# A change to a kernel

A Trainium2 kernel in raw Bass. Each change is traced through the code before it is run; then its result is given, and at the end why.

## The inputs

From the reference program:

~~~python
kernel_name = 'mk_dlrm_tower_d1_rec_r8_87b1d5'
~~~

The reference program's inputs, by name, type and shape:

~~~text
dense_ctx: float32 [512, 16]
ids: int32 [512, 40]
tbl_0: float32 [12500, 64]
tbl_1: float32 [1250, 64]
tbl_2: float32 [1000, 64]
tbl_3: float32 [1000, 64]
tbl_4: float32 [1250, 64]
tbl_5: float32 [1000, 64]
tbl_6: float32 [1000, 64]
tbl_7: float32 [12500, 64]
tbl_8: float32 [1000, 64]
tbl_9: float32 [125000, 64]
tbl_10: float32 [1250, 64]
tbl_11: float32 [1250, 64]
tbl_12: float32 [1000, 64]
tbl_13: float32 [1250, 64]
tbl_14: float32 [1250, 64]
tbl_15: float32 [125000, 64]
tbl_16: float32 [12500, 64]
tbl_17: float32 [12500, 64]
tbl_18: float32 [125000, 64]
tbl_19: float32 [12500, 64]
tbl_20: float32 [1000, 64]
tbl_21: float32 [1250, 64]
tbl_22: float32 [1250, 64]
tbl_23: float32 [1000, 64]
tbl_24: float32 [1250, 64]
tbl_25: float32 [1000, 64]
tbl_26: float32 [12500, 64]
tbl_27: float32 [1250, 64]
tbl_28: float32 [1000, 64]
tbl_29: float32 [12500, 64]
tbl_30: float32 [1250, 64]
tbl_31: float32 [1000, 64]
tbl_32: float32 [1250, 64]
tbl_33: float32 [1250, 64]
tbl_34: float32 [1000, 64]
tbl_35: float32 [1000, 64]
tbl_36: float32 [1000, 64]
tbl_37: float32 [1250, 64]
tbl_38: float32 [1250, 64]
tbl_39: float32 [1250, 64]
W_top1: float32 [796, 512]
b_top1: float32 [512]
W_top2: float32 [512, 256]
b_top2: float32 [256]
W_top3: float32 [256, 1]
L0_rec_W: float32 [780, 64, 64]
~~~

## The kernel

This version passes the check below.

~~~python
from contextlib import ExitStack
import numpy as np
import concourse.bass as bass
from concourse import mybir
F32 = mybir.dt.float32
I32 = mybir.dt.int32
ALU = mybir.AluOpType
ACT = mybir.ActivationFunctionType
P = 128
BATCH = 512
BT = BATCH // P
FIELDS = 40
DIM = 64
HALF = DIM // 2
DENSE = 16
PAIRS = FIELDS * (FIELDS - 1) // 2
KP = FIELDS // 2
QUADS = FIELDS // 4
H1, H2 = 512, 256
BLOCKS = 4
PER_CHUNK = 16
FETCHED_AT = (0, 16)
LOOKED_UP = 2
CODE_RING = 7
G_RING = 4
E_RING = 6
W_RING = 12
P_RING = 8
STEPS = 3
LAG = 7
AHEAD = 1
GATHER_LEAD = 12
PARAMS_AT = 12
def pair(i, j):
    return i * FIELDS - i * (i + 1) // 2 + j - i - 1
def plan_groups():
    groups = []
    for k in reversed(range(KP)):
        groups += [(k, M) for M in range(k // 2 + 1, QUADS)]
        if k % 2 == 0:
            groups.append((k, None))
    first = [(KP - 4, None), (KP - 2, None)]
    return first + [g for g in groups if g not in first]
GROUPS = plan_groups()
NG = len(GROUPS)
NU = NG // 2
CHUNKS = -(-NG // PER_CHUNK)
LAST_ROWS = 2 * (NG - PER_CHUNK * (CHUNKS - 1))
DENSE_AT = 32 * (BLOCKS - 1) + LAST_ROWS
ADDED = [n for n, (_, M) in enumerate(GROUPS) if M is not None and n >= 20 and n // 2 % 2 == 1]
def arrival(k):
    return KP - 1 - k
def pairs_of(n):
    k, M = GROUPS[n]
    return [[k, k], [k, k]] if M is not None else [[k + 1, k], [k, k]]
def first_group(u):
    return next((n for n, (k, _) in enumerate(GROUPS) if arrival(k) >= u), NG)
def last_group(u):
    return max(n for n in range(NG) for ks in pairs_of(n) for k in ks if arrival(k) == u)
SPLIT_FIRST = (0, 2, 3, 1)
FIRST = len(SPLIT_FIRST)
def place(u):
    return SPLIT_FIRST.index(u) if u < FIRST else u
def slot_of(k):
    return arrival(k) % E_RING
def order():
    u = 0
    for n in range(NG):
        while u < KP and first_group(u) - AHEAD <= n:
            yield "fields", u
            u += 1
        yield "group", n
def table_split(rows):
    used = max(d for d in range(1, P + 1) if rows % d == 0)
    return used, rows // used
def tower_kernel(nc, w_units, ids, ids_by_field, tables, dense, w1, b1, w2, b2, w3, out):
    with ExitStack() as ctx:
        def sb(name, shape, dt=F32):
            return ctx.enter_context(nc.sbuf_tensor(name, shape, dt))
        def ps(name, shape, dt=F32):
            return ctx.enter_context(nc.psum_tensor(name, shape, dt))
        def sem(name):
            return ctx.enter_context(nc.semaphore(name))
        ids_sb = sb("ids_sb", [P, FIELDS * BT], I32)
        ident = sb("ident", [P, P])
        looked_up = [2 * (KP - 1 - u) + f for u in range(LOOKED_UP) for f in range(2)]
        splits = {f: table_split(tables[f].shape[0]) for f in looked_up}
        first_row = sb("first_row", [P, len(looked_up)], I32)
        first_row_f = sb("first_row_f", [P, len(looked_up)])
        halves = sb("halves", [P, 62])
        quads = sb("quads", [P, 60])
        rows = sb("rows", [P, G_RING, BT, 2 * DIM])
        E = sb("E", [P, E_RING, BATCH])
        E4 = sb("E4", [P, QUADS, 2, BATCH])
        w_sb = sb("w_sb", [P, W_RING, BLOCKS * P])
        prod = sb("prod", [P, P_RING, 2, 2, BATCH])
        scratch = prod[:].rearrange("p a s b n -> p (a s b n)")
        small, at = {}, 0
        for f in looked_up:
            used, c = splits[f]
            small[f] = scratch[0:used, at:at + c * DIM].rearrange("p (c n) -> p c n", c=c)
            at += c * DIM
        ids_wide = scratch[:, at:at + len(looked_up) * BATCH].bitcast(I32).rearrange(
            "p (f n) -> p f n", f=len(looked_up))
        at += len(looked_up) * BATCH
        codes = scratch[:, at:at + CODE_RING * BATCH].rearrange(
            "p (c n) -> p c n", c=CODE_RING)
        z = sb("z", [P, CHUNKS, BATCH])
        w1_sb = sb("w1_sb", [P, CHUNKS, H1])
        w2_sb = sb("w2_sb", [P, H1 // P, H2])
        w3_sb = sb("w3_sb", [P, H2 // P])
        b1_sb = sb("b1_sb", [P, H1 // P])
        b2_sb = sb("b2_sb", [P, H2 // P])
        y_sb = sb("y_sb", [1, BATCH])
        h1 = E[:, 0:H1 // P, :]
        h2 = E[:, H1 // P:H1 // P + H2 // P, :]
        ps_t = ps("ps_t", [P, STEPS, 2, BATCH])
        ps_e = ps("ps_e", [P, BATCH])
        ps_z = ps("ps_z", [P, BATCH])
        free = [(2 * NG + s) % STEPS for s in range(STEPS)]
        h1_bank = [ps_e[:], ps_t[:, free[0], 0, :], ps_t[:, free[0], 1, :], ps_t[:, free[1], 0, :]]
        h2_bank = [ps_t[:, free[1], 1, :], ps_t[:, free[2], 0, :]]
        y_bank = ps_t[:, free[2], 1, :]
        e_bank = [ps_e[:], ps_t[:, STEPS - 1, 0, :], ps_t[:, STEPS - 1, 1, :]] + [ps_e[:]] * (KP - 3)
        ids_loaded = sem("ids_loaded")
        params_loaded = sem("params_loaded")
        wide_loaded = [sem(f"wide_loaded{u}") for u in range(LOOKED_UP)]
        small_loaded = {f: sem(f"small_loaded{f}") for f in looked_up}
        first_row_ready = sem("first_row_ready")
        first_row_cast = sem("first_row_cast")
        code_ready = sem("code_ready")
        code_used = sem("code_used")
        ident_zeroed = sem("ident_zeroed")
        ident_ready = sem("ident_ready")
        sums_zeroed = sem("sums_zeroed")
        sums_ready = sem("sums_ready")
        rows_loaded = [sem(f"rows_loaded{i}") for i in range(G_RING)]
        transposed = sem("transposed")
        e_copied = sem("e_copied")
        e4_placed = [sem(f"e4_placed{u}") for u in range(KP)]
        w_loaded = [sem(f"w_loaded{i}") for i in range(W_RING)]
        step_done = sem("step_done")
        product_ready = sem("product_ready")
        halves_added = sem("halves_added")
        two_reduced = sem("two_reduced")
        z_copied = sem("z_copied")
        z_tail_copied = sem("z_tail_copied")
        h1_summed = sem("h1_summed")
        h1_ready = sem("h1_ready")
        h2_summed = sem("h2_summed")
        h2_ready = sem("h2_ready")
        y_summed = sem("y_summed")
        y_ready = sem("y_ready")
        stored = sem("stored")
        code_list = [[(f, c) for c in range(max(splits[f][1] for f in looked_up[2 * u:2 * u + 2]))
                      for f in looked_up[2 * u:2 * u + 2] if c < splits[f][1]] for u in range(LOOKED_UP)]
        def wait_rows(eng, u):
            g = u - LOOKED_UP
            eng.wait_ge(rows_loaded[g % G_RING], 16 * 2 * BT * (g // G_RING + 1))
        block = ctx.enter_context(nc.Block())
        @block.sync
        def _(sp):
            sp.dma_start(ids_sb[:], ids).then_inc(ids_loaded, 16)
            for u in range(LOOKED_UP):
                sp.dma_start(ids_wide[:, 2 * u:2 * u + 2, :], ids_by_field[None, looked_up[2 * u]:looked_up[2 * u] + 2, :].
                             to_broadcast([P, 2, BATCH])).then_inc(wide_loaded[u], 16)
                for f in looked_up[2 * u:2 * u + 2]:
                    sp.dma_start(small[f], tables[f].rearrange("(p c) n -> p c n", p=splits[f][0])).then_inc(
                        small_loaded[f], 16)
            def load_params():
                for c in range(CHUNKS):
                    sp.dma_start(w1_sb[:, c, :], w1[c]).then_inc(params_loaded, 16)
                sp.dma_start(z[DENSE_AT:DENSE_AT + DENSE, CHUNKS - 1, :], dense).then_inc(params_loaded, 16)
                sp.dma_start(w2_sb[:], w2).then_inc(params_loaded, 16)
                sp.dma_start(w3_sb[:], w3).then_inc(params_loaded, 16)
                sp.dma_start(b1_sb[:], b1).then_inc(params_loaded, 16)
                sp.dma_start(b2_sb[:], b2).then_inc(params_loaded, 16)
            def load_weights(m):
                if m >= W_RING:
                    sp.wait_ge(step_done, 4 * (m - W_RING) + 4)
                sp.dma_start(w_sb[:, m % W_RING, :], w_units[m]).then_inc(w_loaded[m % W_RING], 16)
            for m in range(W_RING):
                load_weights(m)
            for kind, at in order():
                if kind == "fields":
                    if at == PARAMS_AT:
                        load_params()
                elif at % 2 == 1 and at // 2 + W_RING < NU:
                    load_weights(at // 2 + W_RING)
            sp.wait_ge(y_ready, 1)
            sp.dma_start(out, y_sb[:]).then_inc(stored, 16)
            sp.wait_ge(stored, 16)
        @block.gpsimd
        def _(pool):
            pool.memset(ident[:], 0.0).then_inc(ident_zeroed, 1)
            pool.wait_ge(ident_zeroed, 1)
            pool.affine_select(out=ident[:], in_=ident[:], compare_op=ALU.not_equal, fill=1.0, base=0,
                               pattern=[[-1, P]], channel_multiplier=1).then_inc(ident_ready, 1)
            for i, f in enumerate(looked_up):
                pool.iota(first_row[:, i:i + 1], pattern=[[0, 1]], base=0,
                          channel_multiplier=splits[f][1]).then_inc(first_row_ready, 1)
            pool.wait_ge(ids_loaded, 16)
            def gather(u):
                k = KP - 1 - u
                g = u - LOOKED_UP
                if g >= G_RING:
                    pool.wait_ge(transposed, g - G_RING + 1)
                for f in range(2):
                    for b in range(BT):
                        col = (2 * k + f) * BT + b
                        pool.indirect_dma_start(
                            rows[:, g % G_RING, b, f * DIM:(f + 1) * DIM], None, tables[2 * k + f],
                            bass.IndirectOffsetOnAxis(ap=ids_sb[:, col:col + 1], axis=0),
                        ).then_inc(rows_loaded[g % G_RING], 16)
            def add_halves(n):
                pool.wait_ge(product_ready, 2 * n + 2)
                pool.tensor_tensor(prod[:, n % P_RING, 0, :, :], prod[:, n % P_RING, 0, :, :],
                                   prod[:, n % P_RING, 1, :, :], ALU.add).then_inc(halves_added, 1)
            u = LOOKED_UP
            for n in range(NG):
                while u < KP and first_group(u) <= n + GATHER_LEAD:
                    gather(u)
                    u += 1
                if n in ADDED:
                    add_halves(n)
        @block.scalar
        def _(act):
            def copy_fields(u):
                k = KP - 1 - u
                if u < LOOKED_UP:
                    act.wait_ge(code_used, sum(len(codes_of) for codes_of in code_list[:u + 1]))
                else:
                    act.wait_ge(transposed, u - LOOKED_UP + 1)
                if u >= E_RING:
                    act.wait_ge(product_ready, 2 * last_group(u - E_RING) + 2)
                    act.wait_ge(e4_placed[u - E_RING], 64)
                act.activation(E[:, slot_of(k), :], e_bank[u], ACT.Copy).then_inc(e_copied, 1)
                if k < 2:
                    return
                act.wait_ge(e_copied, place(u) + 1)
                for f in range(2):
                    for h in range(2):
                        to, of = (2 * (k % 2) + f) * HALF, f * DIM + h * HALF
                        act.dma_start(E4[to:to + HALF, k // 2, h, :], E[of:of + HALF, slot_of(k), :]).then_inc(
                            e4_placed[u], 16)
            def copy_z(c):
                act.wait_ge(two_reduced, PER_CHUNK // 2 * (c + 1))
                act.activation(z[:, c, :], ps_z[:], ACT.Copy).then_inc(z_copied, 1)
            for u in SPLIT_FIRST:
                copy_fields(u)
            for kind, at in order():
                if kind == "fields":
                    if at >= FIRST:
                        copy_fields(at)
                elif at % 2 == 1 and at > LAG and (at - LAG + 2) % PER_CHUNK == 0:
                    copy_z((at - LAG) // PER_CHUNK)
            copy_z(CHUNKS - 2)
            act.wait_ge(two_reduced, NU)
            top = 32 * (BLOCKS - 1)
            act.activation(z[0:top, CHUNKS - 1, :], ps_z[0:top, :], ACT.Copy).then_inc(z_copied, 1)
            act.wait_ge(params_loaded, 16 * (CHUNKS + 5))
            for m in range(H1 // P):
                act.wait_ge(h1_summed, m + 1)
                act.activation(h1[:, m, :], h1_bank[m], ACT.Relu, bias=b1_sb[:, m:m + 1]).then_inc(h1_ready, 1)
            for m in range(H2 // P):
                act.wait_ge(h2_summed, m + 1)
                act.activation(h2[:, m, :], h2_bank[m], ACT.Relu, bias=b2_sb[:, m:m + 1]).then_inc(h2_ready, 1)
            act.wait_ge(y_summed, 1)
            act.activation(y_sb[:], y_bank[0:1, :], ACT.Copy).then_inc(y_ready, 1)
        @block.vector
        def _(dve):
            dve.memset(halves[:], 0.0).then_inc(sums_zeroed, 1)
            dve.memset(quads[:], 0.0).then_inc(sums_zeroed, 1)
            dve.wait_ge(sums_zeroed, 2)
            for h in range(2):
                dve.memset(halves[h * DIM:(h + 1) * DIM, 30 + h:31 + h], 1.0).then_inc(sums_ready, 1)
            for t in range(4):
                dve.memset(quads[t * HALF:(t + 1) * HALF, 28 + t:29 + t], 1.0).then_inc(sums_ready, 1)
            dve.wait_ge(first_row_ready, len(looked_up))
            dve.tensor_copy(first_row_f[:], first_row[:]).then_inc(first_row_cast, 1)
            dve.wait_ge(first_row_cast, 1)
            def encode(u):
                before = sum(len(codes_of) for codes_of in code_list[:u])
                dve.wait_ge(wide_loaded[u], 16)
                for j, (f, c) in enumerate(code_list[u], start=before):
                    if j >= CODE_RING:
                        dve.wait_ge(code_used, j - CODE_RING + 1)
                    used, i = splits[f][0], looked_up.index(f)
                    dve.tensor_scalar(codes[0:used, j % CODE_RING, :], ids_wide[0:used, i, :], float(c),
                                      first_row_f[0:used, i:i + 1], ALU.subtract, ALU.is_equal).then_inc(
                                          code_ready, 1)
            def multiply(n):
                k, M = GROUPS[n]
                if n >= P_RING:
                    dve.wait_ge(two_reduced, (n - P_RING) // 2 + 1)
                if M is None:
                    dve.wait_ge(e_copied, max(place(arrival(k)), place(arrival(k + 1))) + 1)
                elif k == 2 * M - 1:
                    for m in (2 * M, 2 * M + 1):
                        dve.wait_ge(e4_placed[arrival(m)], 64)
                for s in range(2):
                    if M is not None:
                        multiplier = E4[:, M, s, None, :].to_broadcast([P, 2, BATCH])
                    elif s == 0:
                        multiplier = E[:, slot_of(k + 1):slot_of(k + 1) + 2, :]
                    else:
                        multiplier = E[:, slot_of(k + 1), None, :].to_broadcast([P, 2, BATCH])
                    dve.wait_ge(step_done, 2 * n + s + 1)
                    dve.tensor_tensor(prod[:, n % P_RING, s, :, :], ps_t[:, (2 * n + s) % STEPS, :, :], multiplier,
                                      ALU.mult).then_inc(product_ready, 1)
            for u in range(LOOKED_UP):
                encode(u)
            for n in range(NG):
                multiply(n)
            dve.wait_ge(two_reduced, NU)
            top = 32 * (BLOCKS - 1)
            dve.tensor_copy(z[top:top + LAST_ROWS, CHUNKS - 1, :],
                            ps_z[top:top + LAST_ROWS, :]).then_inc(z_tail_copied, 1)
        @block.tensor
        def _(pe):
            def look_up_fields(u):
                before = sum(len(codes_of) for codes_of in code_list[:u])
                for j, (f, c) in enumerate(code_list[u], start=before):
                    if u == 1 and j - before in FETCHED_AT:
                        transpose_fields(LOOKED_UP + FETCHED_AT.index(j - before))
                    if c == 0:
                        pe.wait_ge(small_loaded[f], 16)
                    pe.wait_ge(code_ready, j + 1)
                    half = f % 2 * DIM
                    pe.matmul(e_bank[u][half:half + DIM, :], small[f][:, c, :],
                              codes[0:splits[f][0], j % CODE_RING, :],
                              start=(c == 0), stop=(c == splits[f][1] - 1)).then_inc(code_used, 1)
            def transpose_fields(u):
                wait_rows(pe, u)
                if u >= 3:
                    pe.wait_ge(e_copied, u if u > 3 else 1)
                for b in range(BT):
                    last = pe.transpose(e_bank[u][:, b * P:(b + 1) * P], rows[:, (u - LOOKED_UP) % G_RING, b, :],
                                        ident[:])
                last.then_inc(transposed, 1)
            def products(n):
                m = n // 2
                if n % 2 == 0:
                    pe.wait_ge(w_loaded[m % W_RING], 16 * (m // W_RING + 1))
                pe.wait_ge(e_copied, max(place(arrival(k)) for ks in pairs_of(n) for k in ks) + 1)
                for s in range(2):
                    step = 2 * n + s
                    if step == STEPS - 1:
                        pe.wait_ge(e_copied, FIRST)
                    if step >= STEPS:
                        pe.wait_ge(product_ready, step - STEPS + 1)
                    for j in range(2):
                        at, col = j * DIM, (n % 2 * 2 + s) * P
                        last = pe.matmul(ps_t[:, step % STEPS, j, :], w_sb[at:at + DIM, m % W_RING, col:col + P],
                                         E[at:at + DIM, slot_of(pairs_of(n)[s][j]), :], start=True, stop=True)
                    last.then_inc(step_done, 1)
            def reduce_two(n):
                c, q = divmod(n // 2, PER_CHUNK // 2)
                if c >= 1 and q == 0:
                    pe.wait_ge(z_copied, c)
                for g in (n, n + 1):
                    pe.wait_ge(product_ready, 2 * g + 2)
                    if g in ADDED:
                        pe.wait_ge(halves_added, ADDED.index(g) + 1)
                for s in range(2):
                    for g in (n, n + 1):
                        if s == 1 and g in ADDED:
                            continue
                        if GROUPS[g][1] is None:
                            ones = halves[:, 30 - 4 * q - 2 * s:62 - 4 * q - 2 * s]
                        else:
                            ones = quads[:, 28 - 4 * q:60 - 4 * q]
                        for j in range(2):
                            to = 32 * (2 * (g % 2) + j)
                            last = pe.matmul(ps_z[to:to + 32, :], ones, prod[:, g % P_RING, s, j, :],
                                             start=(q == 0 and s == 0),
                                             stop=((q == PER_CHUNK // 2 - 1 or n == NG - 2)
                                                   and (s == 1 or g in ADDED)))
                last.then_inc(two_reduced, 1)
            pe.wait_ge(ident_ready, 1)
            pe.wait_ge(sums_ready, 6)
            for u in range(LOOKED_UP):
                look_up_fields(u)
            for kind, at in order():
                if kind == "fields":
                    if at >= FIRST:
                        transpose_fields(at)
                else:
                    products(at)
                    if at >= LAG and at % 2 == 1:
                        reduce_two(at - LAG)
            def sum_h1(m, c0, c1):
                for c in range(c0, c1):
                    used = DENSE_AT + DENSE if c == CHUNKS - 1 else P
                    last = pe.matmul(h1_bank[m], w1_sb[0:used, c, m * P:(m + 1) * P], z[0:used, c, :],
                                     start=(c == 0), stop=(c == CHUNKS - 1))
                return last
            reduce_two(NG - 6)
            pe.wait_ge(params_loaded, 16 * (CHUNKS + 5))
            pe.wait_ge(z_copied, CHUNKS - 2)
            pe.wait_ge(e_copied, KP)
            sum_h1(0, 0, CHUNKS - 2)
            reduce_two(NG - 4)
            sum_h1(0, CHUNKS - 2, CHUNKS - 1)
            pe.wait_ge(product_ready, 2 * NG - 2)
            sum_h1(1, 0, CHUNKS - 1)
            reduce_two(NG - 2)
            for m in range(2, H1 // P):
                sum_h1(m, 0, CHUNKS - 1)
            pe.wait_ge(z_copied, CHUNKS)
            pe.wait_ge(z_tail_copied, 1)
            for m in range(H1 // P):
                sum_h1(m, CHUNKS - 1, CHUNKS).then_inc(h1_summed, 1)
            for c in range(H1 // P):
                pe.wait_ge(h1_ready, c + 1)
                for m in range(H2 // P):
                    last = pe.matmul(h2_bank[m], w2_sb[:, c, m * P:(m + 1) * P], h1[:, c, :],
                                     start=(c == 0), stop=(c == H1 // P - 1))
                    if c == H1 // P - 1:
                        last.then_inc(h2_summed, 1)
            for c in range(H2 // P):
                pe.wait_ge(h2_ready, c + 1)
                last = pe.matmul(y_bank[0:1, :], w3_sb[:, c:c + 1], h2[:, c, :],
                                 start=(c == 0), stop=(c == H2 // P - 1))
            last.then_inc(y_summed, 1)
def z_rows():
    at = np.full((CHUNKS, P), -1)
    for n, (k, M) in enumerate(GROUPS):
        for j in range(2):
            row = at[n // PER_CHUNK, 32 * (2 * (n % 2) + j) + 4 * (n // 2 % (PER_CHUNK // 2)):][:4]
            if M is not None:
                row[:] = [pair(2 * k + j, 4 * M + t) for t in range(4)]
            else:
                row[1 - j] = pair(2 * k + 2, 2 * k + 3) if j == 0 else pair(2 * k, 2 * k + 1)
                row[2:] = [pair(2 * k + j, 2 * k + 2), pair(2 * k + j, 2 * k + 3)]
    at[CHUNKS - 1, DENSE_AT:DENSE_AT + DENSE] = PAIRS + np.arange(DENSE)
    return at
def weight_index():
    d, e = np.arange(DIM)[:, None], np.arange(DIM)[None, :]
    at = np.full((NG, 2, 2, DIM, P), PAIRS * DIM * DIM)
    for n, (k, M) in enumerate(GROUPS):
        for j in range(2):
            if M is not None:
                for s in range(2):
                    for t in range(4):
                        at[n, s, j, :, t * HALF:(t + 1) * HALF] = (
                            pair(2 * k + j, 4 * M + t) * DIM * DIM + d * DIM + (e + s * HALF))[:, :HALF]
            else:
                for t in range(2):
                    at[n, 1, j, :, t * DIM:(t + 1) * DIM] = pair(2 * k + j, 2 * k + 2 + t) * DIM * DIM + d * DIM + e
        if M is None:
            at[n, 0, 0, :, DIM:] = pair(2 * k + 2, 2 * k + 3) * DIM * DIM + d * DIM + e
            at[n, 0, 1, :, :DIM] = pair(2 * k, 2 * k + 1) * DIM * DIM + e * DIM + d
    return at
def kernel(**inputs):
    from concourse import bacc
    from concourse.bass_utils import run_bass_kernel_spmd
    a = {k: np.asarray(v) for k, v in inputs.items()}
    f32 = a["L0_rec_W"].dtype
    w = np.concatenate([a["L0_rec_W"].reshape(-1), np.zeros(1, f32)])
    w_units = w[weight_index()].reshape(NU, 2, 2, 2, DIM, P).transpose(0, 3, 4, 1, 2, 5)
    w1 = np.concatenate([a["W_top1"], np.zeros((1, H1), f32)])[z_rows()]
    arrays = {
        "w_units": w_units.reshape(NU, P, BLOCKS * P),
        "ids_t": a["ids"].reshape(BT, P, FIELDS).transpose(1, 2, 0).reshape(P, FIELDS * BT),
        "ids_by_field": a["ids"].T,
        "dense_t": a["dense_ctx"].T,
        "w1": w1,
        "b1": a["b_top1"].reshape(H1 // P, P).T,
        "w2": a["W_top2"].reshape(H1 // P, P, H2).transpose(1, 0, 2),
        "b2": a["b_top2"].reshape(H2 // P, P).T,
        "w3": a["W_top3"].reshape(H2 // P, P).T,
    }
    for f in range(FIELDS):
        arrays[f"tbl_{f}"] = a[f"tbl_{f}"]
    arrays = {f"in_{k}": np.ascontiguousarray(v) for k, v in arrays.items()}
    nc = bacc.Bacc("TRN2", target_bir_lowering=False, num_devices=1)
    ap = {k: nc.dram_tensor(k, v.shape, mybir.dt.from_np(v.dtype), kind="ExternalInput").ap()
          for k, v in arrays.items()}
    out = nc.dram_tensor("out_y", (1, BATCH), F32, kind="ExternalOutput").ap()
    tower_kernel(nc, ap["in_w_units"], ap["in_ids_t"], ap["in_ids_by_field"], [ap[f"in_tbl_{f}"] for f in range(FIELDS)],
                 ap["in_dense_t"], ap["in_w1"], ap["in_b1"], ap["in_w2"], ap["in_b2"], ap["in_w3"], out)
    r = run_bass_kernel_spmd(nc, [arrays], core_ids=[0])
    return r.results[0]["out_y"].reshape(BATCH, 1)
~~~

## The check

Each version is built for the chip and then run in the instruction-level simulator with its race detector on. The run must end, and the outputs must be finite and agree with the reference within bounds. A version can fail by a data race, a semaphore race, a deadlock, NaN or inf, wrong values, a read of memory that it has not written, or a refusal by the build. The simulator fills memory that was never written with NaN and refuses most reads of bytes that still belong to an earlier tile. The race detector takes semaphore waits and drains, with what follows from them, as order. Queue order serves between TensorE's matmuls and transposes, except in the row-tile case below; on another engine it does not order a compute instruction's write after an earlier compute instruction's read, whatever the distance. It also counts as data races, when nothing orders them, two engines on one PSUM bank and 32-partition quadrant, reads included; two matmuls from different row tiles of one tiling mode into one bank and quadrant; and two Pool instructions in which different Q7 cores both read or both write the same 16 partitions, the cores being counted from each operand's start partition. A wait on an engine's compute instruction covers its earlier compute instructions. Most reads of SBUF or PSUM bytes last written under another tensor's name are refused, padding included.

## Change 1, to the kernel above

~~~diff
--- before.py
+++ after.py
@@ -24,30 +24,39 @@
 CODE_RING = 7
 G_RING = 4
 E_RING = 6
-W_RING = 12
+W_RING = 8
 P_RING = 8
+B_RING = 6
 STEPS = 3
 LAG = 7
-AHEAD = 1
 GATHER_LEAD = 12
 PARAMS_AT = 12
+WIDE = 8
+WIDE_K = KP - WIDE // 2
+BATCHED = (12, 10, 8, 7, 6, 5, 4, 3, 2, 1)
+BATCHED_FROM, BATCHED_EVERY = 7, (13, 3)
 def pair(i, j):
     return i * FIELDS - i * (i + 1) // 2 + j - i - 1
 def plan_groups():
     groups = []
     for k in reversed(range(KP)):
-        groups += [(k, M) for M in range(k // 2 + 1, QUADS)]
+        groups += [(k, M) for M in range(k // 2 + 1, QUADS - (WIDE // 4 if k in BATCHED else 0))]
         if k % 2 == 0:
             groups.append((k, None))
     first = [(KP - 4, None), (KP - 2, None)]
     return first + [g for g in groups if g not in first]
 GROUPS = plan_groups()
 NG = len(GROUPS)
-NU = NG // 2
-CHUNKS = -(-NG // PER_CHUNK)
-LAST_ROWS = 2 * (NG - PER_CHUNK * (CHUNKS - 1))
-DENSE_AT = 32 * (BLOCKS - 1) + LAST_ROWS
-ADDED = [n for n, (_, M) in enumerate(GROUPS) if M is not None and n >= 20 and n // 2 % 2 == 1]
+NC = NG // 2
+NB = len(BATCHED)
+NU = NC + NB
+CHUNKS = NG // PER_CHUNK
+B_PAIRS = 2 * WIDE * NB
+B_REST = B_PAIRS - P
+ALL_CHUNKS = CHUNKS + 2
+DENSE_AT = 64
+ADDED_COUPLES = (12, 13, 15, 18, 20, 21, 23, 25, 26, 27, 28, 30, 32, 33, 34, 35, 36, 37, 38)
+ADDED = [n for n in range(NG) if n // 2 in ADDED_COUPLES]
 def arrival(k):
     return KP - 1 - k
 def pairs_of(n):
@@ -55,21 +64,40 @@
     return [[k, k], [k, k]] if M is not None else [[k + 1, k], [k, k]]
 def first_group(u):
     return next((n for n, (k, _) in enumerate(GROUPS) if arrival(k) >= u), NG)
-def last_group(u):
-    return max(n for n in range(NG) for ks in pairs_of(n) for k in ks if arrival(k) == u)
+def ahead(u):
+    return 1 if u < 8 else 4
 SPLIT_FIRST = (0, 2, 3, 1)
 FIRST = len(SPLIT_FIRST)
+WIDE_AFTER = (1, 2)
 def place(u):
     return SPLIT_FIRST.index(u) if u < FIRST else u
 def slot_of(k):
     return arrival(k) % E_RING
 def order():
-    u = 0
+    u = j = units = 0
     for n in range(NG):
-        while u < KP and first_group(u) - AHEAD <= n:
+        while u < KP and first_group(u) - ahead(u) <= n:
             yield "fields", u
             u += 1
         yield "group", n
+        if n in WIDE_AFTER:
+            yield "rows", WIDE_AFTER.index(n)
+        units += n % 2
+        if n % 2 and j < NB and arrival(BATCHED[j]) < u and units >= (
+                BATCHED_FROM + BATCHED_EVERY[0] * j // BATCHED_EVERY[1]):
+            yield "batched", j
+            j += 1
+            units += 1
+UNITS = [(kind, at) for kind, at in order() if kind == "batched" or kind == "group" and at % 2 == 0]
+FIRST_STEP = {}
+for m, (kind, at) in enumerate(UNITS):
+    FIRST_STEP[kind, at] = BLOCKS * m
+    if kind == "group":
+        FIRST_STEP[kind, at + 1] = BLOCKS * m + 2
+def last_step(u):
+    k = KP - 1 - u
+    return max([FIRST_STEP["group", n] + 1 for n in range(NG) for ks in pairs_of(n) if k in ks]
+               + [FIRST_STEP["batched", j] + 3 for j in range(NB) if BATCHED[j] == k])
 def table_split(rows):
     used = max(d for d in range(1, P + 1) if rows % d == 0)
     return used, rows // used
@@ -90,10 +118,13 @@
         halves = sb("halves", [P, 62])
         quads = sb("quads", [P, 60])
         rows = sb("rows", [P, G_RING, BT, 2 * DIM])
+        wide_rows = sb("wide_rows", [P, BT, WIDE * DIM])
         E = sb("E", [P, E_RING, BATCH])
-        E4 = sb("E4", [P, QUADS, 2, BATCH])
+        E4 = sb("E4", [P, QUADS - 1, 2, BATCH])
         w_sb = sb("w_sb", [P, W_RING, BLOCKS * P])
         prod = sb("prod", [P, P_RING, 2, 2, BATCH])
+        batched = sb("batched", [P, B_RING, 2, WIDE, DIM])
+        zt = sb("zt", [P, BT, B_PAIRS])
         scratch = prod[:].rearrange("p a s b n -> p (a s b n)")
         small, at = {}, 0
         for f in looked_up:
@@ -105,8 +136,8 @@
         at += len(looked_up) * BATCH
         codes = scratch[:, at:at + CODE_RING * BATCH].rearrange(
             "p (c n) -> p c n", c=CODE_RING)
-        z = sb("z", [P, CHUNKS, BATCH])
-        w1_sb = sb("w1_sb", [P, CHUNKS, H1])
+        z = sb("z", [P, ALL_CHUNKS, BATCH])
+        w1_sb = sb("w1_sb", [P, ALL_CHUNKS, H1])
         w2_sb = sb("w2_sb", [P, H1 // P, H2])
         w3_sb = sb("w3_sb", [P, H2 // P])
         b1_sb = sb("b1_sb", [P, H1 // P])
@@ -117,10 +148,11 @@
         ps_t = ps("ps_t", [P, STEPS, 2, BATCH])
         ps_e = ps("ps_e", [P, BATCH])
         ps_z = ps("ps_z", [P, BATCH])
-        free = [(2 * NG + s) % STEPS for s in range(STEPS)]
+        free = [(BLOCKS * NU + s) % STEPS for s in range(STEPS)]
         h1_bank = [ps_e[:], ps_t[:, free[0], 0, :], ps_t[:, free[0], 1, :], ps_t[:, free[1], 0, :]]
         h2_bank = [ps_t[:, free[1], 1, :], ps_t[:, free[2], 0, :]]
         y_bank = ps_t[:, free[2], 1, :]
+        turn_bank = [ps_e[:], ps_t[:, free[2], 0, :]]
         e_bank = [ps_e[:], ps_t[:, STEPS - 1, 0, :], ps_t[:, STEPS - 1, 1, :]] + [ps_e[:]] * (KP - 3)
         ids_loaded = sem("ids_loaded")
         params_loaded = sem("params_loaded")
@@ -134,7 +166,10 @@
         ident_ready = sem("ident_ready")
         sums_zeroed = sem("sums_zeroed")
         sums_ready = sem("sums_ready")
+        wide_rows_loaded = [sem(f"wide_rows_loaded{u}") for u in range(LOOKED_UP, FIRST)]
         rows_loaded = [sem(f"rows_loaded{i}") for i in range(G_RING)]
+        rows_turned = sem("rows_turned")
+        rows_copied = sem("rows_copied")
         transposed = sem("transposed")
         e_copied = sem("e_copied")
         e4_placed = [sem(f"e4_placed{u}") for u in range(KP)]
@@ -144,7 +179,9 @@
         halves_added = sem("halves_added")
         two_reduced = sem("two_reduced")
         z_copied = sem("z_copied")
-        z_tail_copied = sem("z_tail_copied")
+        batched_summed = sem("batched_summed")
+        zt_turned = sem("zt_turned")
+        zt_copied = sem("zt_copied")
         h1_summed = sem("h1_summed")
         h1_ready = sem("h1_ready")
         h2_summed = sem("h2_summed")
@@ -154,9 +191,15 @@
         stored = sem("stored")
         code_list = [[(f, c) for c in range(max(splits[f][1] for f in looked_up[2 * u:2 * u + 2]))
                       for f in looked_up[2 * u:2 * u + 2] if c < splits[f][1]] for u in range(LOOKED_UP)]
+        def rows_of(u, b):
+            if u < FIRST:
+                at = (KP - 1 - u - WIDE_K) * 2 * DIM
+                return wide_rows[:, b, at:at + 2 * DIM]
+            return rows[:, (u - FIRST) % G_RING, b, :]
+        def rows_semaphore(u):
+            return wide_rows_loaded[u - LOOKED_UP] if u < FIRST else rows_loaded[(u - FIRST) % G_RING]
         def wait_rows(eng, u):
-            g = u - LOOKED_UP
-            eng.wait_ge(rows_loaded[g % G_RING], 16 * 2 * BT * (g // G_RING + 1))
+            eng.wait_ge(rows_semaphore(u), 16 * 2 * BT * (1 if u < FIRST else (u - FIRST) // G_RING + 1))
         block = ctx.enter_context(nc.Block())
         @block.sync
         def _(sp):
@@ -168,25 +211,24 @@
                     sp.dma_start(small[f], tables[f].rearrange("(p c) n -> p c n", p=splits[f][0])).then_inc(
                         small_loaded[f], 16)
             def load_params():
-                for c in range(CHUNKS):
+                for c in range(ALL_CHUNKS):
                     sp.dma_start(w1_sb[:, c, :], w1[c]).then_inc(params_loaded, 16)
-                sp.dma_start(z[DENSE_AT:DENSE_AT + DENSE, CHUNKS - 1, :], dense).then_inc(params_loaded, 16)
+                sp.dma_start(z[DENSE_AT:DENSE_AT + DENSE, ALL_CHUNKS - 1, :], dense).then_inc(params_loaded, 16)
                 sp.dma_start(w2_sb[:], w2).then_inc(params_loaded, 16)
                 sp.dma_start(w3_sb[:], w3).then_inc(params_loaded, 16)
                 sp.dma_start(b1_sb[:], b1).then_inc(params_loaded, 16)
                 sp.dma_start(b2_sb[:], b2).then_inc(params_loaded, 16)
             def load_weights(m):
                 if m >= W_RING:
-                    sp.wait_ge(step_done, 4 * (m - W_RING) + 4)
+                    sp.wait_ge(step_done, BLOCKS * (m - W_RING + 1))
                 sp.dma_start(w_sb[:, m % W_RING, :], w_units[m]).then_inc(w_loaded[m % W_RING], 16)
             for m in range(W_RING):
                 load_weights(m)
             for kind, at in order():
-                if kind == "fields":
-                    if at == PARAMS_AT:
-                        load_params()
-                elif at % 2 == 1 and at // 2 + W_RING < NU:
-                    load_weights(at // 2 + W_RING)
+                if kind == "fields" and at == PARAMS_AT:
+                    load_params()
+                elif (kind, at) in UNITS and UNITS.index((kind, at)) + W_RING < NU:
+                    load_weights(UNITS.index((kind, at)) + W_RING)
             sp.wait_ge(y_ready, 1)
             sp.dma_start(out, y_sb[:]).then_inc(stored, 16)
             sp.wait_ge(stored, 16)
@@ -202,18 +244,17 @@
             pool.wait_ge(ids_loaded, 16)
             def gather(u):
                 k = KP - 1 - u
-                g = u - LOOKED_UP
-                if g >= G_RING:
-                    pool.wait_ge(transposed, g - G_RING + 1)
+                if u >= FIRST + G_RING:
+                    pool.wait_ge(transposed, u - G_RING - LOOKED_UP + 1)
                 for f in range(2):
                     for b in range(BT):
                         col = (2 * k + f) * BT + b
                         pool.indirect_dma_start(
-                            rows[:, g % G_RING, b, f * DIM:(f + 1) * DIM], None, tables[2 * k + f],
+                            rows_of(u, b)[:, f * DIM:(f + 1) * DIM], None, tables[2 * k + f],
                             bass.IndirectOffsetOnAxis(ap=ids_sb[:, col:col + 1], axis=0),
-                        ).then_inc(rows_loaded[g % G_RING], 16)
+                        ).then_inc(rows_semaphore(u), 16)
             def add_halves(n):
-                pool.wait_ge(product_ready, 2 * n + 2)
+                pool.wait_ge(product_ready, FIRST_STEP["group", n] + 2)
                 pool.tensor_tensor(prod[:, n % P_RING, 0, :, :], prod[:, n % P_RING, 0, :, :],
                                    prod[:, n % P_RING, 1, :, :], ALU.add).then_inc(halves_added, 1)
             u = LOOKED_UP
@@ -232,7 +273,7 @@
                 else:
                     act.wait_ge(transposed, u - LOOKED_UP + 1)
                 if u >= E_RING:
-                    act.wait_ge(product_ready, 2 * last_group(u - E_RING) + 2)
+                    act.wait_ge(product_ready, last_step(u - E_RING) + 1)
                     act.wait_ge(e4_placed[u - E_RING], 64)
                 act.activation(E[:, slot_of(k), :], e_bank[u], ACT.Copy).then_inc(e_copied, 1)
                 if k < 2:
@@ -241,24 +282,41 @@
                 for f in range(2):
                     for h in range(2):
                         to, of = (2 * (k % 2) + f) * HALF, f * DIM + h * HALF
-                        act.dma_start(E4[to:to + HALF, k // 2, h, :], E[of:of + HALF, slot_of(k), :]).then_inc(
+                        act.dma_start(E4[to:to + HALF, k // 2 - 1, h, :], E[of:of + HALF, slot_of(k), :]).then_inc(
                             e4_placed[u], 16)
-            def copy_z(c):
-                act.wait_ge(two_reduced, PER_CHUNK // 2 * (c + 1))
-                act.activation(z[:, c, :], ps_z[:], ACT.Copy).then_inc(z_copied, 1)
+            def copy_rows(u):
+                at = (KP - 1 - u - WIDE_K) * 2 * DIM
+                act.wait_ge(rows_turned, u + 1)
+                act.activation(wide_rows[:, :, at:at + 2 * DIM], ps_e[:].rearrange("p (b n) -> p b n", b=BT),
+                               ACT.Copy).then_inc(rows_copied, 1)
+            def sum_batched(j, b):
+                act.wait_ge(product_ready, FIRST_STEP["batched", j] + b + 1)
+                for i in range(2):
+                    for f in range(WIDE):
+                        at = (2 * j + i) * WIDE + f
+                        products = batched[:, (BT * j + b) % B_RING, i, f, :]
+                        last = act.activation(products, products, ACT.Copy, accum_out=zt[:, b, at:at + 1])
+                last.then_inc(batched_summed, 1)
             for u in SPLIT_FIRST:
                 copy_fields(u)
+            left = []
             for kind, at in order():
-                if kind == "fields":
-                    if at >= FIRST:
-                        copy_fields(at)
-                elif at % 2 == 1 and at > LAG and (at - LAG + 2) % PER_CHUNK == 0:
-                    copy_z((at - LAG) // PER_CHUNK)
-            copy_z(CHUNKS - 2)
-            act.wait_ge(two_reduced, NU)
-            top = 32 * (BLOCKS - 1)
-            act.activation(z[0:top, CHUNKS - 1, :], ps_z[0:top, :], ACT.Copy).then_inc(z_copied, 1)
-            act.wait_ge(params_loaded, 16 * (CHUNKS + 5))
+                if kind == "fields" and at >= FIRST:
+                    copy_fields(at)
+                elif kind == "rows":
+                    copy_rows(at)
+                elif kind == "batched":
+                    left += [(at, b) for b in range(BT)]
+                elif kind == "group" and left and at % 7 in (0, 2, 3, 5):
+                    sum_batched(*left.pop(0))
+            assert len(left) <= (B_REST // (2 * WIDE)) * BT
+            act.wait_ge(zt_turned, 1)
+            act.activation(z[:, CHUNKS, :], turn_bank[0], ACT.Copy).then_inc(zt_copied, 1)
+            for j, b in left:
+                sum_batched(j, b)
+            act.wait_ge(zt_turned, 2)
+            act.activation(z[0:B_REST, CHUNKS + 1, :], turn_bank[1][0:B_REST, :], ACT.Copy).then_inc(zt_copied, 1)
+            act.wait_ge(params_loaded, 16 * (ALL_CHUNKS + 5))
             for m in range(H1 // P):
                 act.wait_ge(h1_summed, m + 1)
                 act.activation(h1[:, m, :], h1_bank[m], ACT.Relu, bias=b1_sb[:, m:m + 1]).then_inc(h1_ready, 1)
@@ -300,22 +358,41 @@
                         dve.wait_ge(e4_placed[arrival(m)], 64)
                 for s in range(2):
                     if M is not None:
-                        multiplier = E4[:, M, s, None, :].to_broadcast([P, 2, BATCH])
+                        multiplier = E4[:, M - 1, s, None, :].to_broadcast([P, 2, BATCH])
                     elif s == 0:
                         multiplier = E[:, slot_of(k + 1):slot_of(k + 1) + 2, :]
                     else:
                         multiplier = E[:, slot_of(k + 1), None, :].to_broadcast([P, 2, BATCH])
-                    dve.wait_ge(step_done, 2 * n + s + 1)
-                    dve.tensor_tensor(prod[:, n % P_RING, s, :, :], ps_t[:, (2 * n + s) % STEPS, :, :], multiplier,
+                    step = FIRST_STEP["group", n] + s
+                    dve.wait_ge(step_done, step + 1)
+                    dve.tensor_tensor(prod[:, n % P_RING, s, :, :], ps_t[:, step % STEPS, :, :], multiplier,
                                       ALU.mult).then_inc(product_ready, 1)
             for u in range(LOOKED_UP):
                 encode(u)
-            for n in range(NG):
-                multiply(n)
-            dve.wait_ge(two_reduced, NU)
-            top = 32 * (BLOCKS - 1)
-            dve.tensor_copy(z[top:top + LAST_ROWS, CHUNKS - 1, :],
-                            ps_z[top:top + LAST_ROWS, :]).then_inc(z_tail_copied, 1)
+            def multiply_batched(j):
+                if j == 0:
+                    dve.wait_ge(e_copied, FIRST)
+                    dve.wait_ge(rows_copied, LOOKED_UP)
+                for b in range(BT):
+                    at, step = BT * j + b, FIRST_STEP["batched", j] + b
+                    if at >= B_RING:
+                        dve.wait_ge(batched_summed, at - B_RING + 1)
+                    dve.wait_ge(step_done, step + 1)
+                    dve.tensor_tensor(batched[:, at % B_RING, :, :, :].rearrange("p i f n -> p i (f n)"),
+                                      ps_t[:, step % STEPS, :, :],
+                                      wide_rows[:, b, None, :].to_broadcast([P, 2, WIDE * DIM]),
+                                      ALU.mult).then_inc(product_ready, 1)
+            def copy_z(c):
+                dve.wait_ge(two_reduced, PER_CHUNK // 2 * (c + 1))
+                dve.tensor_copy(z[:, c, :], ps_z[:]).then_inc(z_copied, 1)
+            for kind, at in order():
+                if kind == "batched":
+                    multiply_batched(at)
+                elif kind == "group":
+                    multiply(at)
+                    if at > LAG and at % 2 == 1 and (at - LAG + 2) % PER_CHUNK == 0:
+                        copy_z((at - LAG) // PER_CHUNK)
+            copy_z(CHUNKS - 1)
         @block.tensor
         def _(pe):
             def look_up_fields(u):
@@ -334,17 +411,37 @@
                 wait_rows(pe, u)
                 if u >= 3:
                     pe.wait_ge(e_copied, u if u > 3 else 1)
+                if u == FIRST:
+                    pe.wait_ge(rows_copied, LOOKED_UP)
                 for b in range(BT):
-                    last = pe.transpose(e_bank[u][:, b * P:(b + 1) * P], rows[:, (u - LOOKED_UP) % G_RING, b, :],
-                                        ident[:])
+                    last = pe.transpose(e_bank[u][:, b * P:(b + 1) * P], rows_of(u, b), ident[:])
                 last.then_inc(transposed, 1)
+            def turn_rows(u):
+                pe.wait_ge(e_copied, FIRST)
+                if u > 0:
+                    pe.wait_ge(rows_copied, u)
+                for b in range(BT):
+                    last = pe.transpose(ps_e[:, b * P:(b + 1) * P], E[:, u, b * P:(b + 1) * P], ident[:])
+                last.then_inc(rows_turned, 1)
+            def batched_products(j):
+                k, m = BATCHED[j], UNITS.index(("batched", j))
+                pe.wait_ge(w_loaded[m % W_RING], 16 * (m // W_RING + 1))
+                pe.wait_ge(e_copied, place(arrival(k)) + 1)
+                for b in range(BT):
+                    step = BLOCKS * m + b
+                    pe.wait_ge(product_ready, step - STEPS + 1)
+                    for i in range(2):
+                        at = i * DIM
+                        last = pe.matmul(ps_t[:, step % STEPS, i, :], E[at:at + DIM, slot_of(k), b * P:(b + 1) * P],
+                                         w_sb[at:at + DIM, m % W_RING, :], start=True, stop=True)
+                    last.then_inc(step_done, 1)
             def products(n):
-                m = n // 2
+                m = FIRST_STEP["group", n] // BLOCKS
                 if n % 2 == 0:
                     pe.wait_ge(w_loaded[m % W_RING], 16 * (m // W_RING + 1))
                 pe.wait_ge(e_copied, max(place(arrival(k)) for ks in pairs_of(n) for k in ks) + 1)
                 for s in range(2):
-                    step = 2 * n + s
+                    step = FIRST_STEP["group", n] + s
                     if step == STEPS - 1:
                         pe.wait_ge(e_copied, FIRST)
                     if step >= STEPS:
@@ -359,7 +456,7 @@
                 if c >= 1 and q == 0:
                     pe.wait_ge(z_copied, c)
                 for g in (n, n + 1):
-                    pe.wait_ge(product_ready, 2 * g + 2)
+                    pe.wait_ge(product_ready, FIRST_STEP["group", g] + 2)
                     if g in ADDED:
                         pe.wait_ge(halves_added, ADDED.index(g) + 1)
                 for s in range(2):
@@ -374,8 +471,7 @@
                             to = 32 * (2 * (g % 2) + j)
                             last = pe.matmul(ps_z[to:to + 32, :], ones, prod[:, g % P_RING, s, j, :],
                                              start=(q == 0 and s == 0),
-                                             stop=((q == PER_CHUNK // 2 - 1 or n == NG - 2)
-                                                   and (s == 1 or g in ADDED)))
+                                             stop=(q == PER_CHUNK // 2 - 1 and (s == 1 or g in ADDED)))
                 last.then_inc(two_reduced, 1)
             pe.wait_ge(ident_ready, 1)
             pe.wait_ge(sums_ready, 6)
@@ -385,32 +481,47 @@
                 if kind == "fields":
                     if at >= FIRST:
                         transpose_fields(at)
+                elif kind == "rows":
+                    turn_rows(at)
+                elif kind == "batched":
+                    batched_products(at)
                 else:
                     products(at)
                     if at >= LAG and at % 2 == 1:
                         reduce_two(at - LAG)
-            def sum_h1(m, c0, c1):
-                for c in range(c0, c1):
-                    used = DENSE_AT + DENSE if c == CHUNKS - 1 else P
+            def sum_h1(m, chunks):
+                for c in chunks:
+                    used = DENSE_AT + DENSE if c == ALL_CHUNKS - 1 else P
                     last = pe.matmul(h1_bank[m], w1_sb[0:used, c, m * P:(m + 1) * P], z[0:used, c, :],
-                                     start=(c == 0), stop=(c == CHUNKS - 1))
+                                     start=(c == 0), stop=(c == ALL_CHUNKS - 1))
                 return last
+            def turn_zt(i):
+                used = B_REST if i else P
+                for b in range(BT):
+                    last = pe.transpose(turn_bank[i][0:used, b * P:(b + 1) * P], zt[:, b, i * P:i * P + used], ident[:])
+                last.then_inc(zt_turned, 1)
             reduce_two(NG - 6)
-            pe.wait_ge(params_loaded, 16 * (CHUNKS + 5))
-            pe.wait_ge(z_copied, CHUNKS - 2)
             pe.wait_ge(e_copied, KP)
-            sum_h1(0, 0, CHUNKS - 2)
+            pe.wait_ge(batched_summed, BT * (P // (2 * WIDE)))
+            turn_zt(0)
             reduce_two(NG - 4)
-            sum_h1(0, CHUNKS - 2, CHUNKS - 1)
-            pe.wait_ge(product_ready, 2 * NG - 2)
-            sum_h1(1, 0, CHUNKS - 1)
+            pe.wait_ge(params_loaded, 16 * (ALL_CHUNKS + 5))
+            pe.wait_ge(z_copied, CHUNKS - 1)
+            pe.wait_ge(product_ready, BLOCKS * NU - 2)
+            for m in (1, 2):
+                sum_h1(m, range(CHUNKS - 1))
             reduce_two(NG - 2)
-            for m in range(2, H1 // P):
-                sum_h1(m, 0, CHUNKS - 1)
+            sum_h1(3, range(CHUNKS - 1))
+            pe.wait_ge(zt_copied, 1)
+            sum_h1(0, range(CHUNKS - 1))
             pe.wait_ge(z_copied, CHUNKS)
-            pe.wait_ge(z_tail_copied, 1)
             for m in range(H1 // P):
-                sum_h1(m, CHUNKS - 1, CHUNKS).then_inc(h1_summed, 1)
+                sum_h1(m, range(CHUNKS - 1, CHUNKS + 1))
+            pe.wait_ge(batched_summed, BT * NB)
+            turn_zt(1)
+            pe.wait_ge(zt_copied, 2)
+            for m in range(H1 // P):
+                sum_h1(m, range(CHUNKS + 1, ALL_CHUNKS)).then_inc(h1_summed, 1)
             for c in range(H1 // P):
                 pe.wait_ge(h1_ready, c + 1)
                 for m in range(H2 // P):
@@ -424,7 +535,7 @@
                                  start=(c == 0), stop=(c == H2 // P - 1))
             last.then_inc(y_summed, 1)
 def z_rows():
-    at = np.full((CHUNKS, P), -1)
+    at = np.full((ALL_CHUNKS, P), -1)
     for n, (k, M) in enumerate(GROUPS):
         for j in range(2):
             row = at[n // PER_CHUNK, 32 * (2 * (n % 2) + j) + 4 * (n // 2 % (PER_CHUNK // 2)):][:4]
@@ -433,24 +544,35 @@
             else:
                 row[1 - j] = pair(2 * k + 2, 2 * k + 3) if j == 0 else pair(2 * k, 2 * k + 1)
                 row[2:] = [pair(2 * k + j, 2 * k + 2), pair(2 * k + j, 2 * k + 3)]
-    at[CHUNKS - 1, DENSE_AT:DENSE_AT + DENSE] = PAIRS + np.arange(DENSE)
+    at[CHUNKS:].reshape(-1)[:B_PAIRS] = [pair(2 * k + i, FIELDS - WIDE + f)
+                                         for k in BATCHED for i in range(2) for f in range(WIDE)]
+    at[ALL_CHUNKS - 1, DENSE_AT:DENSE_AT + DENSE] = PAIRS + np.arange(DENSE)
     return at
 def weight_index():
     d, e = np.arange(DIM)[:, None], np.arange(DIM)[None, :]
-    at = np.full((NG, 2, 2, DIM, P), PAIRS * DIM * DIM)
-    for n, (k, M) in enumerate(GROUPS):
+    at = np.full((NU, 2, DIM, BLOCKS * P), PAIRS * DIM * DIM)
+    for m, (kind, first) in enumerate(UNITS):
         for j in range(2):
-            if M is not None:
-                for s in range(2):
-                    for t in range(4):
-                        at[n, s, j, :, t * HALF:(t + 1) * HALF] = (
-                            pair(2 * k + j, 4 * M + t) * DIM * DIM + d * DIM + (e + s * HALF))[:, :HALF]
-            else:
+            if kind == "batched":
+                for f in range(WIDE):
+                    at[m, j, :, f * DIM:(f + 1) * DIM] = (
+                        pair(2 * BATCHED[first] + j, FIELDS - WIDE + f) * DIM * DIM + d * DIM + e)
+                continue
+            for n in (first, first + 1):
+                k, M = GROUPS[n]
+                step = [at[m, j, :, (n % 2 * 2 + s) * P:][:, :P] for s in range(2)]
+                if M is not None:
+                    for s in range(2):
+                        for t in range(4):
+                            step[s][:, t * HALF:(t + 1) * HALF] = (
+                                pair(2 * k + j, 4 * M + t) * DIM * DIM + d * DIM + (e + s * HALF))[:, :HALF]
+                    continue
                 for t in range(2):
-                    at[n, 1, j, :, t * DIM:(t + 1) * DIM] = pair(2 * k + j, 2 * k + 2 + t) * DIM * DIM + d * DIM + e
-        if M is None:
-            at[n, 0, 0, :, DIM:] = pair(2 * k + 2, 2 * k + 3) * DIM * DIM + d * DIM + e
-            at[n, 0, 1, :, :DIM] = pair(2 * k, 2 * k + 1) * DIM * DIM + e * DIM + d
+                    step[1][:, t * DIM:(t + 1) * DIM] = pair(2 * k + j, 2 * k + 2 + t) * DIM * DIM + d * DIM + e
+                if j == 0:
+                    step[0][:, DIM:] = pair(2 * k + 2, 2 * k + 3) * DIM * DIM + d * DIM + e
+                else:
+                    step[0][:, :DIM] = pair(2 * k, 2 * k + 1) * DIM * DIM + e * DIM + d
     return at
 def kernel(**inputs):
     from concourse import bacc
@@ -458,7 +580,7 @@
     a = {k: np.asarray(v) for k, v in inputs.items()}
     f32 = a["L0_rec_W"].dtype
     w = np.concatenate([a["L0_rec_W"].reshape(-1), np.zeros(1, f32)])
-    w_units = w[weight_index()].reshape(NU, 2, 2, 2, DIM, P).transpose(0, 3, 4, 1, 2, 5)
+    w_units = w[weight_index()]
     w1 = np.concatenate([a["W_top1"], np.zeros((1, H1), f32)])[z_rows()]
     arrays = {
         "w_units": w_units.reshape(NU, P, BLOCKS * P),
~~~

### Trace

**Step 1. The diff, hunk by hunk.**
- Constants: `W_RING` 12→8, new `B_RING = 6`, `WIDE = 8`, `WIDE_K = 16`, `BATCHED` (10 values of k); `NG`, `CHUNKS`, `NU`, `DENSE_AT`, `ADDED` are redefined.
- `order()` now also yields "rows" and "batched"; `UNITS`, `FIRST_STEP` and `last_step` replace the `2 * n + s` numbering.
- SBUF: `wide_rows`, `batched`, `zt` are new; `E4` has 9 quads; `z` and `w1_sb` have `ALL_CHUNKS`.
- PSUM: `free` is recomputed and `turn_bank` is new, over `ps_e` and a `ps_t` bank.
- Semaphores: `wide_rows_loaded`, `rows_turned`, `rows_copied`, `batched_summed`, `zt_turned`, `zt_copied` are new; `z_tail_copied` is gone.
- sync: params and weights follow `UNITS`. gpsimd: fields 2 and 3 are gathered into `wide_rows`.
- scalar: `copy_rows`, `sum_batched` and the `zt` copies; `copy_z` moves to vector, with `multiply_batched`.
- tensor: `turn_rows`, `batched_products`, `turn_zt`, and a new tail. Host: `z_rows` and `weight_index`.

**Step 2. Sizes.** Groups per k from 19 down to 0: 0,1,1,2,2,3,3,2,4,3,5,4,4,5,5,6,6,7,7,10, so `NG = 80`. Then `NC = 40`, `NU = 50`, `CHUNKS = 5`, `ALL_CHUNKS = 7`, `B_PAIRS = 2*8*10 = 160`, `B_REST = 32`, `DENSE_AT = 64`.

**Step 3. Does SBUF hold it?** In bytes per partition: ids 640, ident 512, first_row pair 32, halves and quads 488, rows 8192, wide_rows 8192, E 12288, E4 36864, w_sb 16384, prod 65536, batched 24576, zt 2560, z 14336, w1 14336, w2 4096, w3/b1/b2 32, y 2048. The total is 211112. The Trainium skill's SBUF page gives 224 − 16, about 208 KiB. That leaves about 1,700 bytes, more than rounding of a few small tensors takes. PSUM is still 6+1+1 = 8 banks.

**Step 4. Schedule.** The groups open 0 (16,None), 1 (18,None), 2 (17,9), 3 (16,9), 4 (15,8). `first_group(4) = 4`, so "fields 4" is yielded before group 3. "rows 0" follows group 1 and "rows 1" follows group 2. Hence PE reaches `turn_rows(0)` and `turn_rows(1)` before `transpose_fields(4)`, whose wait is `rows_copied, LOOKED_UP`. ACT follows the same order, so there is no cycle. Batched units come after groups 13, 19, 25, 33, 39, 45, 53, 59, 65, 73. All ten appear and the units total 50.

**Step 5. Can `ps_e` be overwritten while it is being copied?** `turn_rows(0)` waits `e_copied, 4`, `turn_rows(1)` waits `rows_copied, 1`, and field 4 waits `rows_copied, 2`. Each write follows the copy of the preceding contents. `turn_rows` reads E slots 0 and 1. Fields 6 and 7 overwrite them after `transposed` 5 and 6, which come later on PE. That is ordered.

**Step 6. E slots and batched reads.** k=12 is arrival 7 and its slot is taken by field 13, yielded at group 30. Its batched unit follows group 13. `last_step` includes `FIRST_STEP["batched", j] + 3`, and ACT waits for one more than that. k=8 (arrival 11) is batched at 25, while field 17 arrives at 52. No wait points forward.

**Step 7. The `batched` ring.** DVE's last trip of unit j waits for `4j - 2` sums. ACT pops at `at % 7 in (0, 2, 3, 5)`. By group 19 it has 4 (2 needed), by 53 it has 23 (22 needed), by 65 it has 30 (30 needed), by 73 it has 35 (34 needed). By 79 it has 38, so `left` is 2 and the assert allows 8. No deadlock arises, and a slot is overwritten only after its sum.

**Step 8. Step numbering and `ps_t`.** Both PE and DVE follow `order()`, and batched units come only after odd groups, so `product_ready` counts steps in order. The wait `step - STEPS + 1` frees the bank. Weight ring: `BLOCKS * (m - W_RING + 1)` is the end of the unit that held the slot.

**Step 9. `ps_z` and `copy_z` on vector.** At group 21, `copy_z(0)` waits `two_reduced` 8; PE does `reduce_two(14)` after products(21), which is the eighth. PE's next reduction waits `z_copied, 1`. The same happens at 37, 53 and 69; chunk 4 is copied after the loop. These calls write all 128 partitions of `z` chunks 0 to 4.

**Step 10. Tail banks.** `free = [200 % 3, ...] = [2, 0, 1]`. `sum_h1(1)` and `sum_h1(2)` use step 2's banks, last read at step 197; the wait `BLOCKS * NU - 2 = 198` covers it. `sum_h1(3)` uses slot 0 (step 198), after `reduce_two(78)` has waited for the last product, 200. `turn_bank[1]` is slot 1, also free by then. `ps_e` is reused for h1 after `zt_copied, 1`. The parameter semaphore collects 7 + 5 loads and is awaited at 16·12.

**Step 11. Who writes `z` chunks 5 and 6 before PE reads them?** Chunk 5 is written whole by `z[:, CHUNKS, :]`. Chunk 6 has two writers: `z[0:B_REST, CHUNKS + 1, :]`, which is partitions 0 to 31, and the load `z[DENSE_AT:DENSE_AT + DENSE, ALL_CHUNKS - 1, :]`, which is 64 to 79. The reader is `used = DENSE_AT + DENSE if c == ALL_CHUNKS - 1 else P`, so `z[0:80, 6, :]`. What fills partitions 32 to 63? No memset of `z` exists anywhere, `copy_z` stops at chunk 4, and `turn_zt(1)` produces 32 rows only. Nothing writes them.

**Step 12. Do zero weights save it?** `z_rows` leaves −1 there, which selects the appended zero row of `w1`. But the operand is still streamed through the matmul, and memory never written is NaN; NaN times 0 is NaN in every h1 output. In the version before, `DENSE_AT = 96 + 8 = 104` and the two copies covered 0:96 and 96:104, so no gap existed. `z` is its own allocation, so no earlier write under that name lies there.

**Step 13. Weighing.** The waits traced close, and the space sum closes with about 1,700 bytes to spare. The gap in `z` chunk 6 is met on every schedule, at the first `sum_h1(0, range(6, 7))`. The forecast is a read of 32 partitions of never-written SBUF; the NaN in the output would be its consequence.

Verdict before the run: it reads memory that it has not written, or goes out of bounds (chance of passing: 4 in 100).

### Result

The version read memory that it had not written, or went out of bounds.

~~~text
RuntimeError: Attempt to read data for sbuf tensor z (id: 20) accessed memory that's partially uninitialized
~~~

## Trying a fix

Steps 11 and 12 found this fault. The message's tensor `z` is read as `z[0:80, 6, :]`, and its "partially uninitialized" part is partitions 32 to 63. A repair can write finite values there, ordered before the read; a zero memset leaves the 80-row contraction unchanged.

~~~diff
--- before.py
+++ after.py
@@ -330,5 +330,6 @@
             dve.memset(halves[:], 0.0).then_inc(sums_zeroed, 1)
             dve.memset(quads[:], 0.0).then_inc(sums_zeroed, 1)
-            dve.wait_ge(sums_zeroed, 2)
+            dve.memset(z[B_REST:DENSE_AT, ALL_CHUNKS - 1, :], 0.0).then_inc(sums_zeroed, 1)
+            dve.wait_ge(sums_zeroed, 3)
             for h in range(2):
                 dve.memset(halves[h * DIM:(h + 1) * DIM, 30 + h:31 + h], 1.0).then_inc(sums_ready, 1)
~~~

The ranges 0:32, 32:64 and 64:80 now meet, and the gap contributes zero times zero. The vector engine waits for three memsets before the six that raise `sums_ready`, and the tensor engine waits for those, so the read is ordered. The memset overlaps neither other writer and needs no new space. The remaining risk is a race or wrong value in the new tail that the error hid; the waits traced there close, so passing is likely. Chance of passing: 87 in 100.

The patched version passed the check.

The run confirms that zeroing partitions 32 to 63 of chunk 6 removes the refused read, and that the traced tail passes the check's simulator; the patched version was not run on a chip. The patch cures the fault: the gap now has a writer that PE's wait on `sums_ready` orders before the read. It costs one memset and one more count on `sums_zeroed`, and gives up no part of the change.

## Why change 1 failed

The deciding rule is the check's: bytes that were never written may as a rule not be read as a matmul's operand, even where their weight is zero. Before the change, `DENSE_AT` followed the end of the copied rows, so the layout itself kept the operand free of gaps.

`z_rows` leaves −1 for the gap, which picks the appended zero row of `w1`, so finite leftovers would add nothing; NaN or inf would spoil the sums. What a chip's SBUF would hold there was not observed.

The trace in hindsight. The forecast made before the first run was right, and steps 11 and 12 decided it. One line of step 1 was false, without bearing on the verdict: it says that on sync the params follow `UNITS`, but `load_params()` still runs under `kind == "fields" and at == PARAMS_AT`, and only the weights follow `UNITS`.

Recounted and confirmed: 80 groups, 50 units, 211112 bytes, sums of 23, 30 and 35 by groups 53, 65 and 73 with 2 left, and `free` as 2, 0, 1. The patched version adds only the memset and its wait and passes, which settles the doubts about space, the `batched` ring, `ps_e` reuse and the tail banks as far as the check goes.

To carry over. When several writers fill an operand that one instruction reads, list each writer's range and confirm that together they cover the reader's range without a gap and are ordered before the read. Zero weight rows do not make unwritten operand rows acceptable to this check.
